# Node-feature table build in the sort stage: direct transposes, two-bank PSUM evacuation, five store columns, work shared by the Scalar and Vector engines

A Trainium2 kernel in raw Bass, reviewed for correctness before it was run.

## The reference

~~~python
import numpy as np
import jax
import jax.numpy as jnp
def _softmax(x, axis=-1):
    return jax.nn.softmax(x, axis=axis)
def _gelu(x):
    return jax.nn.gelu(x, approximate=True)
def _silu(x):
    return jax.nn.silu(x)
def _sigmoid(x):
    return jax.nn.sigmoid(x)
def _layernorm(x, axis=-1, eps=1e-05):
    m = jnp.mean(x, axis=axis, keepdims=True)
    v = jnp.var(x, axis=axis, keepdims=True)
    return (x - m) / jnp.sqrt(v + eps)
def _scatter_add(tgt, idx, src, axis=0):
    return tgt.at[idx].add(src)
def _segment_sum(src, seg, n):
    return jax.ops.segment_sum(src, seg, n)
kernel_name = 'mk_gnn_resnorm_d4_gnn_r32_473abb'
def setup_inputs(seed: int=0):
    np.random.seed(seed)
    _w = jnp.asarray
    def _rec_inputs():
        import jax
        import jax.numpy as jnp
        _gk = jax.random.key(seed)
        x = -0.0006008 + 1.001 * jax.random.normal(jax.random.fold_in(_gk, 1), (3125, 256), jnp.float32)
        src = jax.random.randint(jax.random.fold_in(_gk, 2), (50000,), 0, 3125, jnp.int32)
        dst = jax.random.randint(jax.random.fold_in(_gk, 3), (50000,), 0, 3125, jnp.int32)
        _o = jnp.argsort(dst, stable=True)
        src = src[_o]
        dst = dst[_o]
        edge_type_20 = jax.random.randint(jax.random.fold_in(_gk, 13), (50000,), 0, 20, jnp.int32)
        edge_type_8 = jax.random.randint(jax.random.fold_in(_gk, 14), (50000,), 0, 8, jnp.int32)
        edge_weight1 = jax.random.uniform(jax.random.fold_in(_gk, 15), (50000, 1), jnp.float32, 0.0, 0.999998)
        node_type_4 = jax.random.randint(jax.random.fold_in(_gk, 16), (3125,), 0, 4, jnp.int32)
        return (x, src, dst, edge_type_20, edge_type_8, edge_weight1, node_type_4)
    x, src, dst, edge_type_20, edge_type_8, edge_weight1, node_type_4 = _rec_inputs()
    def _L0_gnn_setup():
        import jax, jax.numpy as jnp
        import numpy as np
        N_NODES = 10000
        N_EDGES = 10000
        NUM_RELS = 20
        IN_FEAT = 256
        OUT_FEAT = 256
        key = jax.random.key(seed)
        k1, k2, k3, k4, k5, k6 = jax.random.split(key, 6)
        h = jax.random.normal(k1, (N_NODES, IN_FEAT), dtype=jnp.float32)
        gain = float(np.sqrt(2.0))
        limit = gain * float(np.sqrt(6.0 / (IN_FEAT + OUT_FEAT)))
        weight = jax.random.uniform(k2, (NUM_RELS, IN_FEAT, OUT_FEAT), dtype=jnp.float32, minval=-limit, maxval=limit)
        norm = jax.random.uniform(k3, (N_EDGES, 1), dtype=jnp.float32)
        edge_src = jax.random.randint(k4, (N_EDGES,), 0, N_NODES, dtype=jnp.int32)
        edge_dst = jax.random.randint(k5, (N_EDGES,), 0, N_NODES, dtype=jnp.int32)
        rel_type = jax.random.randint(k6, (N_EDGES,), 0, NUM_RELS, dtype=jnp.int32)
        return {'h': h, 'weight': weight, 'norm': norm, 'edge_src': edge_src, 'edge_dst': edge_dst, 'rel_type': rel_type}
    _L0_gnn_all = _L0_gnn_setup()
    _L0_gnn_in = {k: v for k, v in _L0_gnn_all.items() if k in ('weight',)}
    del _L0_gnn_all
    def _L1_gnn_setup():
        import jax, jax.numpy as jnp
        import numpy as np
        N_NODES = 10000
        N_EDGES = 10000
        D = 256
        key = jax.random.key(seed)
        k_x, k_w, k_m, k_s, k_d = jax.random.split(key, 5)
        x = jax.random.normal(k_x, (N_NODES, D), dtype=jnp.float32)
        W = jax.random.normal(k_w, (D, D), dtype=jnp.float32)
        M = jax.random.normal(k_m, (D, D), dtype=jnp.float32)
        edge_src = jax.random.randint(k_s, (N_EDGES,), 0, N_NODES, dtype=jnp.int64)
        edge_dst = jax.random.randint(k_d, (N_EDGES,), 0, N_NODES, dtype=jnp.int64)
        return {'x': x, 'W': W, 'M': M, 'edge_src': edge_src, 'edge_dst': edge_dst}
    _L1_gnn_all = _L1_gnn_setup()
    _L1_gnn_in = {k: v for k, v in _L1_gnn_all.items() if k in ('W', 'M')}
    del _L1_gnn_all
    def _L2_gnn_setup():
        import jax, jax.numpy as jnp
        import numpy as np
        N_NODES = 625
        N_EDGES = 10000
        IN_DIM = 256
        OUT_DIM = 256
        N_HEADS = 4
        D_K = OUT_DIM // N_HEADS
        N_NTYPES = 4
        N_RELS = 8
        SQRT_DK = float(np.sqrt(D_K))
        def _typed_matmul(x, W, node_type):
            all_t = jnp.einsum('ni,tio->tno', x, W)
            return all_t[node_type, jnp.arange(x.shape[0])]
        key = jax.random.key(seed)
        ks = jax.random.split(key, 12)
        xav = lambda k, shape, fan: jax.random.normal(k, shape, jnp.float32) * (1.0 / np.sqrt(fan))
        return {'h': jax.random.normal(ks[0], (N_NODES, IN_DIM), jnp.float32), 'k_linears': xav(ks[1], (N_NTYPES, IN_DIM, OUT_DIM), IN_DIM), 'q_linears': xav(ks[2], (N_NTYPES, IN_DIM, OUT_DIM), IN_DIM), 'v_linears': xav(ks[3], (N_NTYPES, IN_DIM, OUT_DIM), IN_DIM), 'a_linears': xav(ks[4], (N_NTYPES, OUT_DIM, OUT_DIM), OUT_DIM), 'relation_att': xav(ks[5], (N_RELS, N_HEADS, D_K, D_K), D_K), 'relation_msg': xav(ks[6], (N_RELS, N_HEADS, D_K, D_K), D_K), 'relation_pri': jnp.ones((N_RELS, N_HEADS), jnp.float32), 'skip': jnp.ones((N_NTYPES,), jnp.float32), 'node_type': jax.random.randint(ks[7], (N_NODES,), 0, N_NTYPES), 'etype': jnp.sort(jax.random.randint(ks[8], (N_EDGES,), 0, N_RELS)), 'row_idx': jax.random.randint(ks[9], (N_EDGES,), 0, N_NODES), 'col_idx': jax.random.randint(ks[10], (N_EDGES,), 0, N_NODES)}
    _L2_gnn_all = _L2_gnn_setup()
    _L2_gnn_in = {k: v for k, v in _L2_gnn_all.items() if k in ('k_linears', 'q_linears', 'v_linears', 'a_linears', 'relation_att', 'relation_msg', 'relation_pri', 'skip')}
    del _L2_gnn_all
    def _L3_gnn_setup():
        import jax, jax.numpy as jnp
        import numpy as np
        N_NODES = 3125
        N_EDGES = 50000
        HIDDEN = 256
        N_LAYERS = 2
        key = jax.random.key(seed)
        k = jax.random.split(key, 7)
        x = jax.random.normal(k[0], (N_NODES, HIDDEN), dtype=jnp.float32)
        edge_index = jax.random.randint(k[1], (2, N_EDGES), 0, N_NODES, dtype=jnp.int64)
        s = 1.0 / np.sqrt(HIDDEN)
        W = jax.random.uniform(k[2], (N_LAYERS, HIDDEN, HIDDEN), jnp.float32, -s, s)
        b = jax.random.uniform(k[3], (N_LAYERS, HIDDEN), jnp.float32, -s, s)
        resW = jax.random.uniform(k[4], (HIDDEN, HIDDEN), jnp.float32, -s, s)
        resb = jax.random.uniform(k[5], (HIDDEN,), jnp.float32, -s, s)
        return {'x': x, 'edge_index': edge_index, 'W': W, 'b': b, 'resW': resW, 'resb': resb}
    _L3_gnn_all = _L3_gnn_setup()
    _L3_gnn_in = {k: v for k, v in _L3_gnn_all.items() if k in ('W', 'b', 'resW', 'resb')}
    del _L3_gnn_all
    return {'x': x, 'src': src, 'dst': dst, 'edge_type_20': edge_type_20, 'edge_type_8': edge_type_8, 'edge_weight1': edge_weight1, 'node_type_4': node_type_4, 'L0_gnn_weight': _L0_gnn_in['weight'], 'L1_gnn_W': _L1_gnn_in['W'], 'L1_gnn_M': _L1_gnn_in['M'], 'L2_gnn_k_linears': _L2_gnn_in['k_linears'], 'L2_gnn_q_linears': _L2_gnn_in['q_linears'], 'L2_gnn_v_linears': _L2_gnn_in['v_linears'], 'L2_gnn_a_linears': _L2_gnn_in['a_linears'], 'L2_gnn_relation_att': _L2_gnn_in['relation_att'], 'L2_gnn_relation_msg': _L2_gnn_in['relation_msg'], 'L2_gnn_relation_pri': _L2_gnn_in['relation_pri'], 'L2_gnn_skip': _L2_gnn_in['skip'], 'L3_gnn_W': _L3_gnn_in['W'], 'L3_gnn_b': _L3_gnn_in['b'], 'L3_gnn_resW': _L3_gnn_in['resW'], 'L3_gnn_resb': _L3_gnn_in['resb']}
def reference(x, src, dst, edge_type_20, edge_type_8, edge_weight1, node_type_4, L0_gnn_weight, L1_gnn_W, L1_gnn_M, L2_gnn_k_linears, L2_gnn_q_linears, L2_gnn_v_linears, L2_gnn_a_linears, L2_gnn_relation_att, L2_gnn_relation_msg, L2_gnn_relation_pri, L2_gnn_skip, L3_gnn_W, L3_gnn_b, L3_gnn_resW, L3_gnn_resb):
    import jax
    import jax.numpy as jnp
    def _L0_gnn_ref(h, weight, norm, edge_src, edge_dst, rel_type):
        import jax, jax.numpy as jnp
        import numpy as np
        N_NODES = 10000
        N_EDGES = 10000
        NUM_RELS = 20
        IN_FEAT = 256
        OUT_FEAT = 256
        h_all = jnp.einsum('ni,rio->nro', h, weight)
        msg = h_all[edge_src, rel_type] * norm
        agg = jax.ops.segment_sum(msg, edge_dst, num_segments=h.shape[0])
        return jax.nn.relu(agg)
    def _L1_gnn_ref(x, W, M, edge_src, edge_dst):
        import jax, jax.numpy as jnp
        import numpy as np
        N_NODES = 10000
        N_EDGES = 10000
        D = 256
        self_term = x @ W
        msg = x @ M
        agg = jax.ops.segment_sum(msg[edge_src], edge_dst, num_segments=x.shape[0])
        return jax.nn.relu(self_term + agg)
    def _L2_gnn_ref(h, k_linears, q_linears, v_linears, a_linears, relation_att, relation_msg, relation_pri, skip, node_type, etype, row_idx, col_idx):
        import jax, jax.numpy as jnp
        import numpy as np
        N_NODES = 625
        N_EDGES = 10000
        IN_DIM = 256
        OUT_DIM = 256
        N_HEADS = 4
        D_K = OUT_DIM // N_HEADS
        N_NTYPES = 4
        N_RELS = 8
        SQRT_DK = float(np.sqrt(D_K))
        def _typed_matmul(x, W, node_type):
            all_t = jnp.einsum('ni,tio->tno', x, W)
            return all_t[node_type, jnp.arange(x.shape[0])]
        n = h.shape[0]
        k = _typed_matmul(h, k_linears, node_type).reshape(n, N_HEADS, D_K)
        q = _typed_matmul(h, q_linears, node_type).reshape(n, N_HEADS, D_K)
        v = _typed_matmul(h, v_linears, node_type).reshape(n, N_HEADS, D_K)
        q_att = jnp.einsum('nhd,rhde->rnhe', q, relation_att)
        v_msg = jnp.einsum('nhd,rhde->rnhe', v, relation_msg)
        aw_q_edge = q_att[etype, col_idx]
        msg_edge = v_msg[etype, row_idx]
        attn_score = jnp.sum(aw_q_edge * k[row_idx], axis=-1)
        score = attn_score * (relation_pri[etype] / SQRT_DK)
        m = jax.ops.segment_max(score, col_idx, num_segments=n)
        ex = jnp.exp(score - m[col_idx])
        denom = jax.ops.segment_sum(ex, col_idx, num_segments=n)
        alpha = ex / denom[col_idx]
        agg = jax.ops.segment_sum(alpha[..., None] * msg_edge, col_idx, num_segments=n)
        agg = agg.reshape(n, OUT_DIM)
        out = _typed_matmul(agg, a_linears, node_type)
        out = jax.nn.sigmoid(skip)[node_type][:, None] * out
        return out
    def _L3_gnn_ref(x, edge_index, W, b, resW, resb):
        import jax, jax.numpy as jnp
        import numpy as np
        N_NODES = 3125
        N_EDGES = 50000
        HIDDEN = 256
        N_LAYERS = 2
        N = x.shape[0]
        loop = jnp.arange(N, dtype=edge_index.dtype)
        src = jnp.concatenate([edge_index[0], loop])
        dst = jnp.concatenate([edge_index[1], loop])
        ew = jnp.ones(src.shape[0], dtype=x.dtype)
        deg = jax.ops.segment_sum(ew, dst, num_segments=N)
        dis = jnp.where(deg > 0, jax.lax.rsqrt(jnp.where(deg > 0, deg, 1.0)), 0.0)
        norm = dis[src] * ew * dis[dst]
        for l in range(W.shape[0]):
            x_res = x
            h = x @ W[l]
            msg = norm[:, None] * h[src]
            agg = jax.ops.segment_sum(msg, dst, num_segments=N) + b[l]
            x = jax.nn.relu(agg + x_res @ resW + resb)
        return x
    edge_index = jnp.stack([src, dst])
    x = _layernorm(x + _L0_gnn_ref(x, L0_gnn_weight, edge_weight1, src, dst, edge_type_20), axis=-1)
    x = _layernorm(x + _L1_gnn_ref(x, L1_gnn_W, L1_gnn_M, src, dst), axis=-1)
    x = _layernorm(x + _L2_gnn_ref(x, L2_gnn_k_linears, L2_gnn_q_linears, L2_gnn_v_linears, L2_gnn_a_linears, L2_gnn_relation_att, L2_gnn_relation_msg, L2_gnn_relation_pri, L2_gnn_skip, node_type_4, edge_type_8, src, dst), axis=-1)
    x = _layernorm(x + _L3_gnn_ref(x, edge_index, L3_gnn_W, L3_gnn_b, L3_gnn_resW, L3_gnn_resb), axis=-1)
    return x
_drawn_inputs = setup_inputs
def setup_inputs(seed=0):
    import zlib
    import numpy as np
    out = dict(_drawn_inputs(seed))
    spreads = {'L2_gnn_relation_pri': (1.0, 0.2), 'L2_gnn_skip': (1.0, 0.6)}
    factors = {}
    for name, (base, spread) in spreads.items():
        noise = np.random.default_rng([zlib.crc32(name.encode()), seed]).standard_normal(out[name].shape)
        drawn = base * np.exp(spread * noise) if base else spread * noise
        out[name] = jnp.asarray(drawn.astype(out[name].dtype))
    for name, factor in factors.items():
        out[name] = (out[name] * factor).astype(out[name].dtype)
    return out
~~~

## The kernel before

This version passed the check below.

Parts that the change does not touch are left out, as marked.

~~~python
from contextlib import ExitStack
import concourse.bass as bass
from concourse import mybir
F32 = mybir.dt.float32
I32 = mybir.dt.int32
BF16 = mybir.dt.bfloat16
I16 = mybir.dt.int16
U16 = mybir.dt.uint16
U8 = mybir.dt.uint8
F16 = mybir.dt.float16
F32R = mybir.dt.float32r
ALU = mybir.AluOpType
ACT = mybir.ActivationFunctionType
AX = mybir.AxisListType
P = 128
NODES = 3125
EDGES = 50000
D = 256
HEADS = 4
DK = D // HEADS
RELS20 = 20
RELS8 = 8
NTYPES = 4
SQRT_DK = 8.0
EPS = 1e-5
NT = -(-NODES // P)
LAST = NODES - (NT - 1) * P
ROWS = NT * P
EJ = -(-EDGES // P)
SPAN = 7
QUARTERS = -(-NT // SPAN)
CELL = SPAN * P
CELL_BITS = 10
CELLS = NT * QUARTERS
KEYS = CELLS + 1
PAD_DST = (NT + 1) * P - 1
SORT_PARTS = 12
TILES = 2 * -(-EDGES // (2 * P))
USED = -(-EDGES // P)
PAIRS = TILES // 2
WINDOWS = NT + 1
ITEMS = PAIRS + NT - 1
UNROLL = 4
RING = 16
LAST_PAIRS = PAIRS % RING
SLOTS = RING + LAST_PAIRS
RELEASE_LAG = 4
FIRST = 32
SPREADS = 8
assert ITEMS % UNROLL == 0 and USED == EJ
ACCW = D + HEADS + 1
SORT_COLS = -(-EJ // SORT_PARTS)
CELL_ITEMS = USED + CELLS - 1
GROUPS = NT + NTYPES - 1
CELL_BANK = 4
REC = 8
F_ROW20, F_SRC, F_ROW8, F_DST, F_WEIGHT = range(5)
NO_DST = 4000.0
BIG = 2.0 ** 127
# ... lines 60 to 64 left out
def sems(ctx, nc, stage, *names):
    return [ctx.enter_context(nc.semaphore(f"{stage}_{n}")) for n in names]
# ... lines 67 to 87 left out
class NodeSort:
    def __init__(self, ctx, nc, m, a):
        sb = lambda name, shape, dt=F32: ctx.enter_context(nc.sbuf_tensor(f"kinds_{name}", shape, dt))
# ... lines 91 to 121 left out
    def vector(self, dve, step):
        m, nc = self.m, self.nc
        K = NTYPES
# ... lines 125 to 155 left out
        W = K + 1
# ... lines 157 to 187 left out
def sort_and_relation_table(nc, m, a):
    with ExitStack() as ctx:
        def sb(name, shape, dt=F32):
            return ctx.enter_context(nc.sbuf_tensor(name, shape, dt))
# ... lines 192 to 215 left out
        item_n = sb("item_n", [1, ITEMS], I32)
        edges_f = sb("edges_f", [1, 6, WINDOWS])
        edges_n = sb("edges_n", [1, 3, WINDOWS], I32)
        rec = sb("rec", [P, EJ, REC])
        pos_i = sb("pos_i", [P, 2, SORT_COLS], I32)
        lane_i = sb("lane_i", [P, 2, SORT_COLS], I32)
        lane = sb("lane", [P, 2, 2, SORT_COLS])
        slots = sb("slots", [P, EJ], I32)
        w20 = sb("w20", [P, 2, RELS20 * D])
        xs = sb("xs0", [P, 2, D])
        xt = sb("xt0", [P, 2, P])
        half = RELS20 * D // 2
        tb = sb("tb0", [P, 2, half])
        (inputs, edges_in, x_in, x_zero, w_in, chain, counted, totals, weighed, placed, slots_ready,
         rec_zero, rec_ready, xs_ready, turned, xt_ready, product, emptied, based, columned, spread_cells) = sems(
            ctx, nc, "sort", "inputs", "edges_in", "x_in", "x_zero", "w_in", "chain", "counted",
            "totals", "weighed", "placed", "slots_ready", "rec_zero", "rec_ready",
            "xs_ready", "turned", "xt_ready", "product", "emptied", "based", "columned", "spread_cells")
        nodes = NodeSort(ctx, nc, m, a)
        scattered = m.scattered
        stored = sems(ctx, nc, "sort", "stored0", "stored1")
        m.spent += (inputs, edges_in, x_in, x_zero, w_in, chain, counted, totals, weighed, placed, slots_ready,
                      rec_zero, rec_ready, xs_ready, turned, xt_ready, product, emptied, based, columned, spread_cells,
                      *stored)
        block = ctx.enter_context(nc.Block(no_gpsimd_drain=True))
        GROUPS20 = RELS20 * D // 512
        HG = GROUPS20 // 2
        table = m.table20.rearrange("(n r) d -> n (r d)", r=RELS20)
        BURST = 8
        def bursts_before(j):
            whole = j // BURST
            return [sum(min(BURST, EJ - g * BURST) for g in range(b, whole, 2)) for b in (0, 1)]
        @block.sync
        def _(sp):
            sp.dma_start(dst_i[:, :], a.dst).then_inc(edges_in, 16)
            sp.dma_start(src_i[:, :], a.src).then_inc(edges_in, 16)
            sp.dma_start(r20_i[:, :], a.rel20).then_inc(inputs, 16)
            sp.dma_start(r8_i[:, :], a.rel8).then_inc(inputs, 16)
            sp.dma_start(weight[:, :], a.weight).then_inc(inputs, 16)
            nodes.sync(sp)
            sp.wait_ge(x_zero, 1)
            sp.dma_start(m.x[:, 0:NT - 1, :], a.x[0:(NT - 1) * P, :].rearrange("(t p) d -> p t d", p=P)).then_inc(x_in, 16)
            sp.dma_start(m.x[0:LAST, NT - 1, :], a.x[(NT - 1) * P:NODES, :]).then_inc(x_in, 16)
            for r in range(RELS20):
                sp.dma_start(w20[:, :, r * D:(r + 1) * D], a.w20[r].rearrange("(k p) d -> p k d", p=P)).then_inc(w_in, 16)
            def store(t, h):
                sp.dma_start(table[t * P:(t + 1) * P, h * half:(h + 1) * half], tb[:, h, :]).then_inc(stored[h], 16)
            for t in range(NT):
                for h in (0, 1):
                    sp.wait_ge(emptied, t * GROUPS20 + (h + 1) * HG)
                    store(t, h)
            sent = [sum(min(BURST, EJ - g * BURST) for g in range(b, -(-EJ // BURST), 2)) for b in (0, 1)]
            for h in (0, 1):
                sp.wait_ge(stored[h], 16 * NT)
                sp.wait_ge(scattered[h], 16 * sent[h])
        @block.gpsimd
        def _(pool):
            nc.gpsimd.memset(least[:, :, :], 0.0).then_inc(weighed, 1)
            nc.gpsimd.memset(rec[:, :, :], 0.0).then_inc(rec_zero, 1)
            pool.wait_ge(rec_ready, 5)
            for j in range(EJ):
                if j % SORT_COLS == 0:
                    pool.wait_ge(slots_ready, j // SORT_COLS + 1)
# ... lines 279 to 283 left out
                    in_=rec[:, j, :], in_offset=None).then_inc(scattered[b], 16)
        @block.scalar
        def _(act):
            act.wait_ge(edges_in, 32)
            act.wait_ge(inputs, 48)
            act.wait_ge(rec_zero, 1)
            nc.scalar.activation(rec[:, :, F_SRC], src_i[:, :], ACT.Copy).then_inc(rec_ready, 1)
            nc.scalar.activation(rec[:, :, F_WEIGHT], weight[:, :], ACT.Copy).then_inc(rec_ready, 1)
            nc.scalar.activation(rec[:, :, F_DST], dst_i[:, :], ACT.Copy).then_inc(rec_ready, 1)
            def load(t):
                if t >= 2:
                    act.wait_ge(turned, t - 1)
                nc.scalar.activation(xs[:, t % 2, :], m.x[:, t, :], ACT.Copy).then_inc(xs_ready, 1)
            def node_tile(t, first, last):
                act.wait_ge(turned, t + 1)
                if not first:
                    act.wait_ge(product, t * GROUPS20)
                nc.scalar.activation(xt[:, :, :], bank(m, 6, 0, D).rearrange("p (k n) -> p k n", k=2),
                                     ACT.Copy).then_inc(xt_ready, 1)
                if not last:
                    load(t + 1)
                for g in range(GROUPS20):
                    if not first and g % HG == 0:
                        act.wait_ge(stored[g // HG], t * 16)
                    act.wait_ge(product, t * GROUPS20 + g + 1)
                    nc.scalar.activation(tb[:, g // HG, (g % HG) * 512:(g % HG + 1) * 512], bank(m, g % 6, 0, 512),
                                         ACT.Copy).then_inc(emptied, 1)
            act.wait_ge(x_in, 32)
            load(0)
            for t in range(NT):
                node_tile(t, t == 0, t == NT - 1)
        @block.tensor
        def _(pe):
            def node_tile(t, first):
                pe.wait_ge(xs_ready, t + 1)
                for k in (0, 1):
                    mm = pe.transpose(bank(m, 6, k * P, (k + 1) * P), xs[:, t % 2, k * P:(k + 1) * P], m.ident[:, :])
                mm.then_inc(turned, 1)
                pe.wait_ge(xt_ready, t + 1)
                for g in range(GROUPS20):
                    if g >= 6:
                        pe.wait_ge(emptied, t * GROUPS20 + g - 5)
                    elif not first and g == 0:
                        pe.wait_ge(emptied, t * GROUPS20)
                    for k in (0, 1):
                        mm = pe.matmul(bank(m, g % 6, 0, 512), xt[:, k, :], w20[:, k, g * 512:(g + 1) * 512],
                                       start=(k == 0), stop=(k == 1))
                    mm.then_inc(product, 1)
            pe.wait_ge(counted, 1)
            pe.matmul(bank(m, 7, 0, KEYS), m.lower[:, :], small[:, 0, 0:KEYS], start=True, stop=True)
            pe.matmul(bank(m, 7, 128, 128 + KEYS), m.ones[:, :], small[:, 0, 0:KEYS], start=True, stop=True).then_inc(totals, 1)
            pe.wait_ge(w_in, 16 * RELS20)
            for t in range(NT):
                node_tile(t, t == 0)
            pe.wait_ge(emptied, NT * GROUPS20)
            pe.wait_ge(based, 1)
            pe.matmul(m.ps[0:KEYS, 7, 256:257], cell_f[:, 3, 0:KEYS], m.ones[0:1, 0:1], start=True, stop=True)
            pe.matmul(m.ps[0:KEYS, 7, 260:261], cell_f[:, 5, 0:KEYS], m.ones[0:1, 0:1], start=True, stop=True).then_inc(columned, 1)
            pe.wait_ge(based, 2)
            pe.matmul(bank(m, 0, 0, CELL_ITEMS), weights[0:KEYS, 0, :], late[0:KEYS, :], start=True, stop=True)
            pe.matmul(bank(m, 1, 0, CELL_ITEMS), weights[0:KEYS, 1, :], late[0:KEYS, :], start=True,
                      stop=True).then_inc(spread_cells, 1)
            nodes.tensor(pe)
        @block.vector
        def _(dve):
# ... lines 349 to 394 left out
            dve.wait_ge(inputs, 48)
            dve.wait_ge(rec_zero, 1)
            nc.vector.scalar_tensor_tensor(rec[:, :, F_ROW20], src_i[:, :], float(RELS20), r20_i[:, :],
                                           ALU.mult, ALU.add).then_inc(rec_ready, 1)
            nc.vector.scalar_tensor_tensor(rec[:, :, F_ROW8], src_i[:, :], float(RELS8), r8_i[:, :],
                                           ALU.mult, ALU.add).then_inc(rec_ready, 1)
            for h in range(1, SORT_PARTS):
                place(h)
            W = WINDOWS
# ... lines 404 to 445 left out
            C = CELLS
# ... lines 447 to 452 left out
            step(nc.vector.tensor_tensor(held[:, 0:C], after[:, 1:C + 1], first[:, 0:C], ALU.subtract))
            step(nc.vector.tensor_scalar(held[:, 0:C], held[:, 0:C], 1.0, None, ALU.max))
            step(nc.vector.memset(base, 0.0))
            step(nc.vector.memset(jump, 0.0))
            step(nc.vector.tensor_tensor_scan(base[:, 1:C + 1], held[:, 0:C], held[:, 0:C], 0.0, ALU.add, ALU.max))
            step(nc.vector.tensor_copy(m.cell_through[:, :], base[:, 1:C + 1]))
            step(nc.vector.tensor_tensor(skew[:, 0:C], first[:, 0:C], base[:, 0:C], ALU.subtract))
            step(nc.vector.tensor_tensor(jump[:, 1:C], skew[:, 0:C - 1], skew[:, 1:C], ALU.subtract))
            dve.sem_inc(based, 1)
            dve.wait_ge(columned, 1)
            step(nc.vector.tensor_copy(cell_by[0:KEYS, 0:1], m.ps[0:KEYS, 7, 256:257]))
            step(nc.vector.tensor_copy(cell_by[0:KEYS, 1:2], m.ps[0:KEYS, 7, 260:261]))
            step(nc.vector.tensor_scalar(weights[0:KEYS, 0, :], m.rowid[0:KEYS, :].to_broadcast([KEYS, P]), 0.5, None, ALU.is_ge))
            step(nc.vector.tensor_copy(weights[0:KEYS, 1, :], cell_by[0:KEYS, 1:2].to_broadcast([KEYS, P])))
            step(nc.vector.memset(late, 1.0))
            step(nc.vector.memset(many, 0.0))
            step(nc.vector.tensor_tensor_scan(m.cell_tile[:, :], late, many, -1.0, ALU.add, ALU.max))
            step(nc.vector.tensor_scalar(late[0:KEYS, :], m.cell_tile[0:KEYS, :], cell_by[0:KEYS, 0:1], None, ALU.is_ge))
            dve.sem_inc(based, 1)
            dve.wait_ge(spread_cells, 1)
            step(nc.vector.tensor_tensor(m.cell_tile[:, :], m.cell_tile[:, :], bank(m, 1, 0, CELL_ITEMS), ALU.subtract))
            step(nc.vector.tensor_scalar(m.cell_tile[:, :], m.cell_tile[:, :], float(USED - 1), None, ALU.min))
# ... lines 475 to 508 left out
I_SLOT, I_NEED, I_WIN = range(3)
def edge_buffers(ctx, nc, m, stage):
    m.g = ctx.enter_context(nc.sbuf_tensor(f"{stage}_g", [P, 2 * SLOTS, D], F32))
    m.onehot = ctx.enter_context(nc.sbuf_tensor(f"{stage}_onehot", [P, 2 * UNROLL, P], F32))
# ... lines 513 to 530 left out
class ItemRegisters:
    SETS = 6
    def __init__(self, eng, m, stage, lo=I_SLOT, hi=I_WIN + 1):
        self.eng, self.m, self.lo, self.hi = eng, m, lo, hi
        self.sets = [[eng.alloc_register(f"{stage}_item{b}_{r}") for r in range(lo, hi)] for b in range(self.SETS)]
# ... lines 536 to 547 left out
    def free(self):
        for held in self.sets:
            for r in held:
                self.eng.free_register(r)
def gather_all(pool, m, table, rows, ahead_of=None, rest_ready=None):
    for p in range(PAIRS):
        if rest_ready is not None and 2 * p == FIRST:
# ... lines 555 to 595 left out
class ItemColumns:
    PARTS = [(b, min(P, TILES - b * P)) for b in range(-(-TILES // P))]
    def __init__(self, ctx, nc, m):
        sb = lambda name, shape: ctx.enter_context(nc.sbuf_tensor(name, shape, F32))
# ... lines 600 to 622 left out
    def scalar(self, act):
        m, nc = self.m, self.nc
        act.wait_ge(self.turned, 1)
        for f in (0, 1):
# ... lines 627 to 629 left out
            b, n = self.PARTS[-1]
            nc.scalar.activation(self.flat[0:n, f, b, :], m.ps[0:n, 4 + f, b * P:(b + 1) * P], ACT.Copy).then_inc(self.copied, 1)
        act.wait_ge(self.placed, 2)
        nc.scalar.activation(m.low[:, :], bank(m, 7, 0, 2 * ITEMS), ACT.Copy).then_inc(self.lowered, 1)
# ... lines 634 to 650 left out
class TileSort:
    GROUP = 32
    SPREAD, OUT = (3, 4, 5), (6, 7)
    def __init__(self, ctx, nc, m, stage, count):
        sb = lambda name, shape, dt=F32: ctx.enter_context(nc.sbuf_tensor(f"{stage}_{name}", shape, dt))
# ... lines 656 to 672 left out
    def spread_key(self, pe, i):
        m = self.m
        if i < self.count:
            if i >= 3:
                pe.wait_ge(self.ranked, i - 2)
            pe.transpose(bank(m, self.SPREAD[i % 3], 0, P), m.tile_key[:, i:i + 1].to_broadcast([P, P]),
                         m.ident[:, :]).then_inc(self.spread, 1)
    def rank_tile(self, dve, i):
        m, nc = self.m, self.nc
# ... lines 682 to 739 left out
class SortedColumns:
    PART = 2 * ITEMS // 4
    def __init__(self, ctx, nc, m, sorter):
        sb = lambda name, shape: ctx.enter_context(nc.sbuf_tensor(name, shape, F32))
# ... lines 744 to 748 left out
        m.spent += [self.turned, self.copied, self.found, self.moved, self.rows_turned, self.rows_copied, self.stored]
    def turn(self, pe):
        m = self.m
        groups = -(-self.sorter.count // self.sorter.GROUP)
# ... lines 753 to 771 left out
    def move(self, dve):
        m, nc = self.m, self.nc
        dve.wait_ge(self.found, 1)
        nc.vector.tensor_tensor(m.near_s[:, :], bank(m, 5, 0, 2 * ITEMS), m.low[:, :], ALU.subtract).then_inc(self.moved, 1)
    def copy(self, act):
        m, nc = self.m, self.nc
        act.wait_ge(self.turned, 1)
        whole = ItemColumns.PARTS[-1][0]
        b, n = ItemColumns.PARTS[-1]
        nc.scalar.activation(self.flat[:, 0:whole, :], bank(m, 4, 0, whole * P).rearrange("p (b e) -> p b e", e=P),
                             ACT.Copy).then_inc(self.copied, 1)
        nc.scalar.activation(self.flat[0:n, b, :], m.ps[0:n, 4, b * P:(b + 1) * P], ACT.Copy).then_inc(self.copied, 1)
    def store(self, act):
        m, nc = self.m, self.nc
        n = self.PART
# ... lines 787 to 790 left out
        for b in range(4):
            nc.scalar.dma_start(m.dst_rows[b * n * P:(b + 1) * n * P].rearrange("(t e) -> t e", e=P),
                                self.rows[0:n, b, :]).then_inc(self.stored, 16)
        act.wait_ge(self.stored, 64)
def aggregate_relations(nc, m):
    with ExitStack() as ctx:
# ... lines 797 to 802 left out
        BANKS = 3
# ... lines 804 to 868 left out
class CellRegisters:
    SETS = 6
    def __init__(self, eng, m):
        self.eng, self.m = eng, m
        self.sets = [[eng.alloc_register(f"cell{b}_{r}") for r in range(2)] for b in range(self.SETS)]
# ... lines 874 to 885 left out
class CellBuild:
    HOTS, KEPT, HALF, BATCH = 4, 3, CELL // 2, 4
    PARTS = ItemColumns.PARTS
    CODE, TURN, FIND, MOVE, BEGIN = 3, 6, 9, 11, 13
    PADDED = -(-CELL_ITEMS // BATCH) * BATCH
    def __init__(self, ctx, nc, m):
        sb = lambda name, shape, dt=F32: ctx.enter_context(nc.sbuf_tensor(f"cells_{name}", shape, dt))
# ... lines 893 to 923 left out
    def count(self, pool):
        self.nc.gpsimd.iota(self.ids_i, [[1, CELL]], base=0, channel_multiplier=0).then_inc(self.counted, 1)
    def store(self, eng, issue, b):
        w, q = divmod(b, QUARTERS)
        eng.wait_ge(self.kept_ready, b + 1)
        issue.dma_start(self.m.cells[w, :, q * CELL:q * CELL + self.width(b)],
                        self.kept[:, b % self.KEPT, 0:self.width(b)]).then_inc(self.stored[b % self.KEPT], 16)
    def stored_all(self, eng):
        for k in range(self.KEPT):
            eng.wait_ge(self.stored[k], 16 * len(range(k, CELLS, self.KEPT)))
    def begin_tensor(self, pe, i):
        m = self.m
# ... lines 936 to 964 left out
    def scalar(self, act):
# ... lines 966 to 969 left out
        for f in (0, 1):
            nc.scalar.activation(self.rows[:, f, 0:whole, :], bank(m, 4 + f, 0, whole * P).rearrange("p (b e) -> p b e", b=whole),
                                 ACT.Copy).then_inc(self.copied, 1)
            nc.scalar.activation(self.rows[0:n, f, b, :], m.ps[0:n, 4 + f, b * P:(b + 1) * P], ACT.Copy).then_inc(self.copied, 1)
        zeros = m.zero[:, :].rearrange("p (o c) -> p o c", o=1).to_broadcast([P, 2, self.HALF])
        both = lambda b: m.ps[:, CELL_BANK + b % 2 * 2:CELL_BANK + b % 2 * 2 + 2, 0:self.HALF]
        act.wait_ge(self.found, 1)
        nc.scalar.activation(self.low_of[:, 0:CELL_ITEMS], bank(m, 7, 0, CELL_ITEMS), ACT.Copy).then_inc(self.columned, 1)
        act.wait_ge(self.columned, 1)
        act.wait_ge(self.moved, 1)
        for b in (0, 1):
# ... lines 981 to 987 left out
        for b in range(CELLS):
            if b >= self.KEPT:
                act.wait_ge(self.stored[b % self.KEPT], 16 * (b // self.KEPT))
            act.wait_ge(self.multiplied, act.snap(reg[b % 3], min_val=1, max_val=CELL_ITEMS))
            nc.scalar.activation(self.kept[:, b % self.KEPT, :].rearrange("p (k c) -> p k c", k=2), both(b),
# ... lines 993 to 1003 left out
    def begin_vector(self, dve, i):
# ... lines 1005 to 1035 left out
        if i == self.MOVE:
            dve.wait_ge(self.found, 1)
            nc.vector.tensor_tensor(self.code_of, bank(m, 6, 0, CELL_ITEMS), m.cell_low[:, :], ALU.subtract).then_inc(self.moved, 1)
            dve.wait_ge(self.moved, 1)
            dve.wait_ge(self.columned, 1)
    def vector(self, dve, i):
        m, nc, B = self.m, self.nc, self.BATCH
# ... lines 1043 to 1053 left out
class CellRing:
    GROUP = 5
    WIDE = GROUP * P
    PER = NT // GROUP
    def __init__(self, ctx, nc, m, stage, slots):
        self.nc, self.m, self.slots = nc, m, slots
        self.a = ctx.enter_context(nc.sbuf_tensor(f"{stage}_cells", [P, slots, self.WIDE], F32R))
# ... lines 1061 to 1063 left out
    def load(self, sp, w):
        for c in range(self.PER):
# ... lines 1066 to 1069 left out
            sp.dma_start(self.a[:, k, :].bitcast(F32),
                         self.m.cells[w, :, c * self.WIDE:(c + 1) * self.WIDE]).then_inc(self.loaded[k], 16)
    def multiply(self, pe, w, g, banks, last):
        c, at = divmod(g, self.GROUP)
        n = w * self.PER + c
# ... lines 1075 to 1084 left out
def convolve(nc, m):
    BANKS, PER, LAG = (0, 1, 2), 17, 4
    with ExitStack() as ctx:
# ... lines 1088 to 1095 left out
        END = -(-(USED + LAG) // PER)
# ... lines 1097 to 1154 left out
def gcn_layer(nc, m, a, layer, source, out=None):
    BANKS, TURNS, PRODUCTS = (0, 1, 2), (3, 4), (5, 6)
    hidden = layer == 0
    with ExitStack() as ctx:
        old = take_spent(m) if hidden else []
        def sb(name, shape, dt=F32):
            return ctx.enter_context(nc.sbuf_tensor(f"gcn{layer}_{name}", shape, dt))
# ... lines 1162 to 1170 left out
        block = ctx.enter_context(nc.Block(no_gpsimd_drain=True))
        def store(sp, t):
            n = min(P, NODES - t * P)
            sp.wait_ge(norm.normed, t + 1)
            sp.dma_start(out[t * P:t * P + n, :], m.x[0:n, t, :]).then_inc(stored, 16)
        @block.sync
        def _(sp):
# ... lines 1178 to 1183 left out
            if not hidden:
                for t in range(NT - 9, NT):
                    store(sp, t)
                sp.wait_ge(stored, 16 * NT)
        @block.tensor
        def _(pe):
            def main(w):
# ... lines 1191 to 1195 left out
                pe.matmul(bank(m, BANKS[w % 3], 0, 2 * D), m.own[:, :], m.parts[:, w, :], start=False,
                          stop=True).then_inc(ring.summed, 1)
            def turn(w):
                pe.wait_ge(joined, w + 1)
                if w >= 2:
                    pe.wait_ge(xt_ready, 2 * w - 2)
                for f, rows in enumerate((agg[:, w % 2, :], source[:, w, :])):
                    for k in (0, 1):
# ... lines 1204 to 1206 left out
            def multiply(w):
                pe.wait_ge(xt_ready, 2 * w + 2)
                if w >= 2:
                    pe.wait_ge(kept, w - 1)
# ... lines 1211 to 1225 left out
        def _(act):
            for t in range(NT):
                nc.scalar.activation(m.parts[:, t, 0:D], m.acc[:, t, 0:D], ACT.Copy).then_inc(split, 1)
            def halve(w):
# ... lines 1230 to 1232 left out
                nc.scalar.activation(half[:, w % 2, :], bank(m, BANKS[w % 3], 0, D), ACT.Copy,
                                     scale=m.dis[:, w:w + 1]).then_inc(halved, 1)
            def keep_turned(w):
                act.wait_ge(turned, w + 1)
                if w >= 2:
                    act.wait_ge(product, w - 1)
                for f, func in enumerate((ACT.Copy, ACT.Copy if hidden else ACT.Relu)):
                    nc.scalar.activation(xt[:, w % 2, f, :, :], bank(m, TURNS[w % 2], f * D, (f + 1) * D)
                                         .rearrange("p (k n) -> p k n", k=2), func).then_inc(xt_ready, 1)
            def rescale(w):
                act.wait_ge(kept, w + 1)
# ... lines 1244 to 1254 left out
        def _(dve):
            def join(w):
# ... lines 1257 to 1259 left out
                nc.vector.scalar_tensor_tensor(agg[:, w % 2, :], bank(m, BANKS[w % 3], D, 2 * D), m.dis[:, w:w + 1],
                                               half[:, w % 2, :], ALU.mult, ALU.add).then_inc(joined, 1)
                dve.wait_ge(joined, w + 1)
                dve.sem_inc(ring.taken, 1)
# ... lines 1264 to 1284 left out
def attention_scores(ctx, nc, m, near_rep, repeated):
    BATCH = 16
    BEST = (7, 4)
    batches = [range(lo, min(lo + BATCH, ITEMS)) for lo in range(0, ITEMS, BATCH)]
    def sb(name, shape, dt=F32):
        return ctx.enter_context(nc.sbuf_tensor(name, shape, dt))
# ... lines 1291 to 1327 left out
    def tensor(pe):
# ... lines 1329 to 1331 left out
        for i in range(total):
# ... lines 1333 to 1341 left out
            if i in near_at:
# ... lines 1343 to 1348 left out
                pe.transpose(m.ps[0:n * HEADS, 5, 0:P], near_rep[:, c * HEADS:(c + n) * HEADS],
                             m.ident[:, :]).then_inc(near_turned, 1)
            if i in turn_at:
                b = turn_at[i]
# ... lines 1353 to 1355 left out
                pe.transpose(m.ps[0:2 * HEADS * len(items), 5, 0:P],
                             m.scores[:, items[0]:items[-1] + 1, :].rearrange("p i f -> p (i f)"),
                             m.ident[:, :]).then_inc(score_turned, 1)
            if i in back_at:
                b = back_at[i]
                n = 2 * HEADS * len(batches[b])
                pe.wait_ge(top_ready, b + 1)
                if b >= 1:
                    pe.wait_ge(topx_ready, b + 1)
                pe.transpose(bank(m, 6, 0, n), tops[0:n, b % 2, :], m.ident[0:n, 0:n]).then_inc(top_turned, 1)
            k = i - lag
            if 0 <= k < ITEMS:
# ... lines 1368 to 1380 left out
    def scalar(act):
# ... lines 1382 to 1385 left out
        for i in range(total):
            if i + SPREADS - 2 < ITEMS:
                spread_rows(act, nc, m, dst_bc, i + SPREADS - 2, spread_ready, loaded)
            if i - 1 in near_at:
# ... lines 1390 to 1392 left out
                if b >= 2:
                    act.wait_ge(stepped, b - 1)
                nc.scalar.activation(near_t[0:n, b % 2, :], m.ps[0:n, 5, 0:P], ACT.Copy).then_inc(near_copied, 1)
            if i - 1 in back_at:
                b = back_at[i - 1]
# ... lines 1398 to 1514 left out
def attention_sum(ctx, nc, m, scores_released, maxed):
    def sb(name, shape, dt=F32):
        return ctx.enter_context(nc.sbuf_tensor(name, shape, dt))
# ... lines 1518 to 1527 left out
    ACT_HEADS = (2, 3)
# ... lines 1529 to 1635 left out
def attention_edges(nc, m, a):
    with ExitStack() as ctx:
        near_rep = ctx.enter_context(nc.sbuf_tensor("near_rep", [P, 2 * ITEMS * HEADS], F32))
# ... lines 1639 to 1706 left out
class Projection:
    TURNS, PRODUCTS, OWN, SLOTS = (0, 1), (2, 3, 4), (5, 6), 3
    def __init__(self, ctx, nc, m, stage, weight, own):
        sb = lambda name, shape: ctx.enter_context(nc.sbuf_tensor(f"{stage}_{name}", shape, F32))
# ... lines 1711 to 1716 left out
    def load(self, sp):
        for f, weight in enumerate((self.weight, self.own)):
            sp.dma_start(self.w[:, f, :, :], weight.rearrange("(k p) d -> p k d", p=P)).then_inc(self.weights_in, 16)
    def turn(self, pe, t, src, ready):
        if 0 <= t < NT:
            pe.wait_ge(ready, t + 1)
            if t >= 2:
                pe.wait_ge(self.xt_ready, t - 1)
            for k in (0, 1):
                mm = pe.transpose(bank(self.m, self.TURNS[t % 2], k * P, (k + 1) * P),
                                  src[:, t, k * P:(k + 1) * P], self.m.ident[:, :])
            mm.then_inc(self.turned, 1)
    def keep_turned(self, act, t):
        if 0 <= t < NT:
            act.wait_ge(self.turned, t + 1)
            if t >= self.SLOTS:
                act.wait_ge(self.product, t - self.SLOTS + 1)
            self.nc.scalar.activation(self.xt[:, t % self.SLOTS, :, :], bank(self.m, self.TURNS[t % 2], 0, D)
                                      .rearrange("p (k n) -> p k n", k=2), ACT.Copy).then_inc(self.xt_ready, 1)
    def multiply(self, pe, t):
        if 0 <= t < NT:
            if t == 0:
                pe.wait_ge(self.weights_in, 32)
            pe.wait_ge(self.xt_ready, t + 1)
            if t >= 3:
                pe.wait_ge(self.rest, t - 2)
# ... lines 1743 to 1803 left out
def attention_tables(nc, m, a):
    with ExitStack() as ctx:
        old = take_spent(m)
        def sb(name, shape, dt=F32):
            return ctx.enter_context(nc.sbuf_tensor(name, shape, dt))
# ... lines 1809 to 1835 left out
        PARTS = ((0, 2), (2, 6), (6, 11), (11, 18), (18, NT))
        G = GROUPS
        @block.sync
        def _(sp):
# ... lines 1840 to 1855 left out
            for j in (0, 1):
                sp.wait_ge(stored[j], 16 * G)
            for b in (0, 1):
                sp.wait_ge(q_slots[b], 16 * (G // 2))
# ... lines 1860 to 1862 left out
        def _(pool):
            nc.gpsimd.memset(m.acc[:, :, :], 0.0).then_inc(m.cleared, 1)
            pool.wait_ge(into_ready, 1)
            for i in range(G):
# ... lines 1867 to 1870 left out
                for j in (0, 1):
                    pool.wait_ge(even, 4 * i + 2 * j + 2)
                    pool.wait_ge(odd, 4 * i + 2 * j + 2)
                    pool.indirect_dma_start(out=tables[j], out_offset=where,
                                            in_=tb[:, j, :, :].rearrange("p r d -> p (r d)"),
                                            in_offset=None).then_inc(stored[j], 16)
        @block.tensor
        def _(pe):
# ... lines 1879 to 1891 left out
            def load(i):
                pe.load([regs[i % 3]], m.groups[0:1, i, 1:2])
            def turn(i):
                pe.wait_ge(picked, i + 1)
                if i >= 1:
                    pe.wait_ge(xt_ready, i)
                for k in (0, 1):
                    mm = pe.transpose(bank(m, 0, k * P, (k + 1) * P), xc[:, i % 2, k * P:(k + 1) * P], m.ident[:, :])
                mm.then_inc(turned, 1)
            def by_type(i):
                kind = pe.snap(regs[i % 3], min_val=0, max_val=NTYPES - 1)
                pe.wait_ge(xt_ready, i + 1)
                if i >= 1:
                    pe.wait_ge(kv_ready, i)
# ... lines 1906 to 1945 left out
            for r in regs:
                pe.free_register(r)
        def to_table(eng, copy, i, half, done):
            for g in range(half, 8, 2):
                j, h = g // HEADS, g % HEADS
                if i >= 1:
                    eng.wait_ge(stored[j], i * 16)
                eng.wait_ge(product, i * 8 + g + 1)
                copy(tb[:, j, :, h * DK:(h + 1) * DK], bank(m, 4 + g % 4, 0, 512).rearrange("p (r e) -> p r e", r=RELS8)).then_inc(done, 1)
        @block.scalar
        def _(act):
            copy = lambda o, i: nc.scalar.activation(o, i, ACT.Copy)
            act.wait_ge(marks_turned, 1)
            copy(flat[:, :, :], m.ps[0:NT, 0, 0:2 * P].rearrange("p (f n) -> p f n", f=2)).then_inc(marks_flat, 1)
            regs = [act.alloc_register(f"group_tile{k}") for k in range(3)]
            def load(i):
                if i < G:
                    act.load([regs[i % 3]], m.groups[0:1, i, 0:1])
            def pick(i):
                if i < G:
# ... lines 1966 to 1968 left out
                    if i >= 2:
                        act.wait_ge(turned, i - 1)
                    copy(xc[:, i % 2, :], window(xs, act.snap(regs[i % 3], min_val=0, max_val=NT - 1))).then_inc(picked, 1)
            def keep_kv(i):
                if i < G:
                    act.wait_ge(typed, i + 1)
                    if i >= 2:
                        act.wait_ge(kv_turned, i - 1)
                    copy(kv[:, i % 2, :], bank(m, 1, 0, 512)).then_inc(kv_ready, 1)
            for i in range(3):
                load(i)
# ... lines 1980 to 1982 left out
            for i in range(G):
                act.wait_ge(kv_turned, i + 1)
                if i >= 2:
                    act.wait_ge(product, 8 * (i - 1))
                copy(kvt[:, i % 2, :, :], bank(m, 3, 0, 512).rearrange("p (c n) -> p c n", c=4)).then_inc(kvt_ready, 1)
                pick(i + 2)
                load(i + 3)
# ... lines 1990 to 1994 left out
        def _(dve):
# ... lines 1996 to 2019 left out
            def columns(i):
                dve.wait_ge(turned, i + 1)
                if i >= 2:
                    dve.wait_ge(typed, i - 1)
                nc.vector.tensor_copy(xt[:, i % 2, :, :], bank(m, 0, 0, D).rearrange("p (k n) -> p k n", k=2)).then_inc(xt_ready, 1)
            def keep_q(i):
                if i < G:
# ... lines 2027 to 2038 left out
def attention_output(nc, m, a):
    with ExitStack() as ctx:
        def sb(name, shape, dt=F32):
            return ctx.enter_context(nc.sbuf_tensor(name, shape, dt))
# ... lines 2043 to 2152 left out
def four_graph_layers(nc, a, out):
    with ExitStack() as ctx:
        def sb(name, shape, dt=F32):
            return ctx.enter_context(nc.sbuf_tensor(name, shape, dt))
# ... lines 2157 to 2179 left out
        m.iota_i = early.enter_context(nc.sbuf_tensor("iota_i", [P, P], I32))
        m.lower = early.enter_context(nc.sbuf_tensor("lower", [P, P], F32))
        m.item_ids = early.enter_context(nc.sbuf_tensor("item_ids", [1, ITEMS], F32))
        m.ps = ctx.enter_context(nc.psum_tensor("ps", [P, 8, 512], F32))
        m.records = nc.dram_tensor("records", (P * USED, REC), F32, kind="Internal").ap()
        m.table20 = nc.dram_tensor("table20", (ROWS * RELS20, D), F32, kind="Internal").ap()
        m.dst_rows = nc.dram_tensor("dst_rows", (ITEMS * 2 * P,), F32, kind="Internal").ap()
        m.cells = nc.dram_tensor("cells", (NT, P, ROWS), F32, kind="Internal").ap()
        m.sorted_x = nc.dram_tensor("sorted_x", (ROWS, D), F32, kind="Internal").ap()
        m.sorted_marks = nc.dram_tensor("sorted_marks", (ROWS, 2), F32, kind="Internal").ap()
        m.q_rows = nc.dram_tensor("q_rows", (ROWS + GROUPS * P, D), F32, kind="Internal").ap()
        m.table8k = nc.dram_tensor("table8k", ((ROWS + GROUPS * P) * RELS8, D), F32, kind="Internal").ap()
        m.table8v = nc.dram_tensor("table8v", ((ROWS + GROUPS * P) * RELS8, D), F32, kind="Internal").ap()
# ... lines 2193 to 2198 left out
        with ExitStack() as c2:
            made, = sems(c2, nc, "ids", "made")
            m.spent.append(made)
            ids_i = c2.enter_context(nc.sbuf_tensor("ids_i", [1, ITEMS], I32))
# ... lines 2203 to 2230 left out
        m.near_s = c5.enter_context(nc.sbuf_tensor("near_s", [P, 2 * ITEMS], F32))
        m.dst_s = c5.enter_context(nc.sbuf_tensor("dst_s", [P, TILES], F32))
        with ExitStack() as c3:
            m.rec = c3.enter_context(nc.sbuf_tensor("rec_all", [P, TILES, REC], F32))
            m.heavy = c3.enter_context(nc.sbuf_tensor("heavy", [P, 2 * ITEMS], F32))
            reload_records(nc, m)
            m.pick = c3.enter_context(nc.sbuf_tensor("pick", [P, 4, 2 * ITEMS], F32))
            m.low = c3.enter_context(nc.sbuf_tensor("low", [P, 2 * ITEMS], F32))
            m.tile_key = c3.enter_context(nc.sbuf_tensor("tile_key", [P, TILES], F32))
            aggregate_relations(nc, m)
            with ExitStack() as c4:
                m.parts = c4.enter_context(nc.sbuf_tensor("conv_parts", [P, NT, 2 * D], F32R))
# ... lines 2243 to 2245 left out
        m.scores = c5.enter_context(nc.sbuf_tensor("scores", [P, ITEMS, 2 * HEADS], F32))
# ... lines 2247 to 2254 left out
_INS = {
# ... lines 2256 to 2261 left out
def kernel(**inputs):
# ... lines 2263 to 2267 left out
    for short, name in _INS.items():
# ... lines 2269 to 2274 left out
        a.__dict__[short] = nc.dram_tensor(f"in_{short}", v.shape, mybir.dt.from_np(v.dtype), kind="ExternalInput").ap()
    out = nc.dram_tensor("out_x", (NODES, D), F32, kind="ExternalOutput").ap()
# ... lines 2277 to 2280 left out
~~~

## The change

The stage that multiplies every node tile by the twenty relation weights now transposes `m.x` directly, without staging it through `xs`. It evacuates products two PSUM banks at a time as 1024-wide pieces. Each tile's transposed operand is double-buffered, and the next tile is turned in the middle of the current one so that the Tensor engine does not stall at tile edges. The Scalar engine evacuates the first 14 tiles and the Vector engine, once its sort work is done, takes the other 11. Each of the five table columns gets its own store semaphore.

~~~diff
--- before.py
+++ after.py
@@ -221,26 +221,40 @@
         lane_i = sb("lane_i", [P, 2, SORT_COLS], I32)
         lane = sb("lane", [P, 2, 2, SORT_COLS])
         slots = sb("slots", [P, EJ], I32)
         w20 = sb("w20", [P, 2, RELS20 * D])
-        xs = sb("xs0", [P, 2, D])
-        xt = sb("xt0", [P, 2, P])
-        half = RELS20 * D // 2
-        tb = sb("tb0", [P, 2, half])
+        xt = sb("xt0", [P, 2, 2, P])
+        tb = sb("tb0", [P, RELS20 * D // 1024, 1024])
         (inputs, edges_in, x_in, x_zero, w_in, chain, counted, totals, weighed, placed, slots_ready,
-         rec_zero, rec_ready, xs_ready, turned, xt_ready, product, emptied, based, columned, spread_cells) = sems(
+         rec_zero, rec_ready, turned, xt_ready, product, emptied, based, columned, spread_cells) = sems(
             ctx, nc, "sort", "inputs", "edges_in", "x_in", "x_zero", "w_in", "chain", "counted",
             "totals", "weighed", "placed", "slots_ready", "rec_zero", "rec_ready",
-            "xs_ready", "turned", "xt_ready", "product", "emptied", "based", "columned", "spread_cells")
+            "turned", "xt_ready", "product", "emptied", "based", "columned", "spread_cells")
         nodes = NodeSort(ctx, nc, m, a)
         scattered = m.scattered
-        stored = sems(ctx, nc, "sort", "stored0", "stored1")
+        WIDES = RELS20 * D // 1024
+        stored = sems(ctx, nc, "sort", *(f"stored{g}" for g in range(WIDES)))
         m.spent += (inputs, edges_in, x_in, x_zero, w_in, chain, counted, totals, weighed, placed, slots_ready,
-                      rec_zero, rec_ready, xs_ready, turned, xt_ready, product, emptied, based, columned, spread_cells,
+                      rec_zero, rec_ready, turned, xt_ready, product, emptied, based, columned, spread_cells,
                       *stored)
         block = ctx.enter_context(nc.Block(no_gpsimd_drain=True))
-        GROUPS20 = RELS20 * D // 512
-        HG = GROUPS20 // 2
+        PAIRS_OF_BANKS, TURN_AT, BY_ACT = 3, 2, 14
+        def keep_turned(eng, copy, t):
+            eng.wait_ge(turned, t + 1)
+            if t >= 2:
+                eng.wait_ge(product, (t - 1) * WIDES)
+            copy(xt[:, t % 2, :, :], bank(m, 6, 0, D).rearrange("p (k n) -> p k n", k=2)).then_inc(xt_ready, 1)
+        def keep_rows(eng, copy, tiles):
+            for t in tiles:
+                for g in range(WIDES):
+                    n = t * WIDES + g
+                    if t >= 1:
+                        eng.wait_ge(stored[g], t * 16)
+                    eng.wait_ge(product, n + 1)
+                    b = 2 * (n % PAIRS_OF_BANKS)
+                    copy(tb[:, g, :].rearrange("p (b c) -> p b c", b=2), m.ps[:, b:b + 2, :]).then_inc(emptied, 1)
+                    if g == TURN_AT and t + 1 < NT:
+                        keep_turned(eng, copy, t + 1)
         table = m.table20.rearrange("(n r) d -> n (r d)", r=RELS20)
         BURST = 8
         def bursts_before(j):
             whole = j // BURST
@@ -257,17 +271,16 @@
             sp.dma_start(m.x[:, 0:NT - 1, :], a.x[0:(NT - 1) * P, :].rearrange("(t p) d -> p t d", p=P)).then_inc(x_in, 16)
             sp.dma_start(m.x[0:LAST, NT - 1, :], a.x[(NT - 1) * P:NODES, :]).then_inc(x_in, 16)
             for r in range(RELS20):
                 sp.dma_start(w20[:, :, r * D:(r + 1) * D], a.w20[r].rearrange("(k p) d -> p k d", p=P)).then_inc(w_in, 16)
-            def store(t, h):
-                sp.dma_start(table[t * P:(t + 1) * P, h * half:(h + 1) * half], tb[:, h, :]).then_inc(stored[h], 16)
             for t in range(NT):
-                for h in (0, 1):
-                    sp.wait_ge(emptied, t * GROUPS20 + (h + 1) * HG)
-                    store(t, h)
+                for g in range(WIDES):
+                    sp.wait_ge(emptied, t * WIDES + g + 1)
+                    sp.dma_start(table[t * P:(t + 1) * P, g * 1024:(g + 1) * 1024], tb[:, g, :]).then_inc(stored[g], 16)
+            for g in range(WIDES):
+                sp.wait_ge(stored[g], 16 * NT)
             sent = [sum(min(BURST, EJ - g * BURST) for g in range(b, -(-EJ // BURST), 2)) for b in (0, 1)]
             for h in (0, 1):
-                sp.wait_ge(stored[h], 16 * NT)
                 sp.wait_ge(scattered[h], 16 * sent[h])
         @block.gpsimd
         def _(pool):
             nc.gpsimd.memset(least[:, :, :], 0.0).then_inc(weighed, 1)
@@ -289,54 +302,43 @@
             act.wait_ge(rec_zero, 1)
             nc.scalar.activation(rec[:, :, F_SRC], src_i[:, :], ACT.Copy).then_inc(rec_ready, 1)
             nc.scalar.activation(rec[:, :, F_WEIGHT], weight[:, :], ACT.Copy).then_inc(rec_ready, 1)
             nc.scalar.activation(rec[:, :, F_DST], dst_i[:, :], ACT.Copy).then_inc(rec_ready, 1)
-            def load(t):
-                if t >= 2:
-                    act.wait_ge(turned, t - 1)
-                nc.scalar.activation(xs[:, t % 2, :], m.x[:, t, :], ACT.Copy).then_inc(xs_ready, 1)
-            def node_tile(t, first, last):
-                act.wait_ge(turned, t + 1)
-                if not first:
-                    act.wait_ge(product, t * GROUPS20)
-                nc.scalar.activation(xt[:, :, :], bank(m, 6, 0, D).rearrange("p (k n) -> p k n", k=2),
-                                     ACT.Copy).then_inc(xt_ready, 1)
-                if not last:
-                    load(t + 1)
-                for g in range(GROUPS20):
-                    if not first and g % HG == 0:
-                        act.wait_ge(stored[g // HG], t * 16)
-                    act.wait_ge(product, t * GROUPS20 + g + 1)
-                    nc.scalar.activation(tb[:, g // HG, (g % HG) * 512:(g % HG + 1) * 512], bank(m, g % 6, 0, 512),
-                                         ACT.Copy).then_inc(emptied, 1)
-            act.wait_ge(x_in, 32)
-            load(0)
-            for t in range(NT):
-                node_tile(t, t == 0, t == NT - 1)
+            copy = lambda o, i: nc.scalar.activation(o, i, ACT.Copy)
+            keep_turned(act, copy, 0)
+            keep_rows(act, copy, range(BY_ACT))
         @block.tensor
         def _(pe):
-            def node_tile(t, first):
-                pe.wait_ge(xs_ready, t + 1)
+            def turn(t):
+                if t >= 1:
+                    pe.wait_ge(xt_ready, t)
                 for k in (0, 1):
-                    mm = pe.transpose(bank(m, 6, k * P, (k + 1) * P), xs[:, t % 2, k * P:(k + 1) * P], m.ident[:, :])
+                    mm = pe.transpose(bank(m, 6, k * P, (k + 1) * P), m.x[:, t, k * P:(k + 1) * P], m.ident[:, :])
                 mm.then_inc(turned, 1)
+            def node_tile(t):
                 pe.wait_ge(xt_ready, t + 1)
-                for g in range(GROUPS20):
-                    if g >= 6:
-                        pe.wait_ge(emptied, t * GROUPS20 + g - 5)
-                    elif not first and g == 0:
-                        pe.wait_ge(emptied, t * GROUPS20)
-                    for k in (0, 1):
-                        mm = pe.matmul(bank(m, g % 6, 0, 512), xt[:, k, :], w20[:, k, g * 512:(g + 1) * 512],
-                                       start=(k == 0), stop=(k == 1))
+                for g in range(WIDES):
+                    n = t * WIDES + g
+                    if n >= PAIRS_OF_BANKS:
+                        pe.wait_ge(emptied, n - PAIRS_OF_BANKS + 1)
+                    b = 2 * (n % PAIRS_OF_BANKS)
+                    for h in (0, 1):
+                        c = (2 * g + h) * 512
+                        for k in (0, 1):
+                            mm = pe.matmul(bank(m, b + h, 0, 512), xt[:, t % 2, k, :], w20[:, k, c:c + 512],
+                                           start=(k == 0), stop=(k == 1))
                     mm.then_inc(product, 1)
+                    if g == TURN_AT and t + 1 < NT:
+                        turn(t + 1)
             pe.wait_ge(counted, 1)
             pe.matmul(bank(m, 7, 0, KEYS), m.lower[:, :], small[:, 0, 0:KEYS], start=True, stop=True)
             pe.matmul(bank(m, 7, 128, 128 + KEYS), m.ones[:, :], small[:, 0, 0:KEYS], start=True, stop=True).then_inc(totals, 1)
+            pe.wait_ge(x_in, 32)
+            turn(0)
             pe.wait_ge(w_in, 16 * RELS20)
             for t in range(NT):
-                node_tile(t, t == 0)
-            pe.wait_ge(emptied, NT * GROUPS20)
+                node_tile(t)
+            pe.wait_ge(emptied, NT * WIDES)
             pe.wait_ge(based, 1)
             pe.matmul(m.ps[0:KEYS, 7, 256:257], cell_f[:, 3, 0:KEYS], m.ones[0:1, 0:1], start=True, stop=True)
             pe.matmul(m.ps[0:KEYS, 7, 260:261], cell_f[:, 5, 0:KEYS], m.ones[0:1, 0:1], start=True, stop=True).then_inc(columned, 1)
             pe.wait_ge(based, 2)
@@ -458,8 +460,10 @@
             step(nc.vector.tensor_copy(m.cell_through[:, :], base[:, 1:C + 1]))
             step(nc.vector.tensor_tensor(skew[:, 0:C], first[:, 0:C], base[:, 0:C], ALU.subtract))
             step(nc.vector.tensor_tensor(jump[:, 1:C], skew[:, 0:C - 1], skew[:, 1:C], ALU.subtract))
             dve.sem_inc(based, 1)
+            dve.wait_ge(emptied, BY_ACT * WIDES)
+            keep_rows(dve, nc.vector.tensor_copy, range(BY_ACT, NT))
             dve.wait_ge(columned, 1)
             step(nc.vector.tensor_copy(cell_by[0:KEYS, 0:1], m.ps[0:KEYS, 7, 256:257]))
             step(nc.vector.tensor_copy(cell_by[0:KEYS, 1:2], m.ps[0:KEYS, 7, 260:261]))
             step(nc.vector.tensor_scalar(weights[0:KEYS, 0, :], m.rowid[0:KEYS, :].to_broadcast([KEYS, P]), 0.5, None, ALU.is_ge))
~~~

## The check

The check is the build for the chip, then a run in the instruction-level simulator with its race detector on. The run must end, and the outputs must be finite and agree with the reference within bounds. The ways it can end:

A. it passes
B. a data race: two accesses to the same memory (SBUF, PSUM or DRAM) that nothing orders, a PSUM bank conflict among them
C. a semaphore race: a wait that different increments can meet, or an increment or clear that is not ordered with a wait and can change what the wait sees
D. deadlock or hang: instructions wait on each other for ever, whether the build finds the cycle, the simulator stops, or the run times out
E. NaN or inf turns up in an output or on the way
F. wrong values: finite, but they differ from the reference by more than the check allows
G. a read of memory that was never written or still holds another tile's data, or an access out of bounds
H. the build refuses the kernel: no space, an operand or instruction that the hardware rules do not allow, or a check of the builder such as low-precision accumulation
I. the chip stops the program with an error

## The review, before the run

The numbers are `NT` = 25, `WIDES` = 5120/1024 = 5, 125 pieces in all, `BY_ACT` = 14, and a handover at piece 70.

**Product banks 0–5.** Piece n uses banks `2 * (n % 3)` and the next one. PE refills a pair after `pe.wait_ge(emptied, n - PAIRS_OF_BANKS + 1)`, so n−2 evacuations are done, which covers piece n−3, the last user of that pair. The reader waits for `product` at n+1. That increment sits on the last of four matmuls, and PE finishes matmuls in order. Each bank has its own closed `start`/`stop` group. Safe.

**Bank 6.** `turn(t)` waits for `xt_ready` at t, so the copy of tile t−1 has left the bank. The copy waits for `turned` at t+1. Nothing else shown uses bank 6 during the loop. The totals and the later column matmuls are in bank 7, as before.

**`xt` slots.** Slot `t % 2` last served tile t−2, whose matmuls end at product (t−1)·5. That is exactly `eng.wait_ge(product, (t - 1) * WIDES)`. Tiles 0 and 1 are first uses. Safe.

**`tb` and the stores.** Piece (t, g) is written after `stored[g]` reaches 16t. Its store is issued after `emptied` reaches 5t+g+1. Only one DMA is therefore in flight per `stored[g]`, so partial increments of two transfers cannot mix. SP drains all five at 16·25 before the block ends.

**Handover, the place that deserves the least trust.** `emptied` and `xt_ready` now have two incrementing engines.
- For `emptied`, DVE first executes `dve.wait_ge(emptied, BY_ACT * WIDES)`, that is 70, the whole of ACT's count. No threshold up to 70 can be met by DVE.
- For `xt_ready`, ACT provides 1 to 15, because at t=13 it also keeps tile 14. DVE's first is number 16, behind `turned` ≥ 16. PE issues `turn(15)` only after waiting for `xt_ready` ≥ 15. The chain is ordered explicitly.
- DVE's first write to `xt` slot 1 (tile 15) waits for product 70, past tile 13.
- DVE's first writes to `tb` wait for `stored[g]` at 224, past ACT's last piece in that column.

**Progress.** PE turns tile t+1 after its g=2 matmuls. The evacuating engine keeps that tile after its g=2 copy. PE needs it only at the next tile. Pieces 3 and 4 need only earlier copies. DVE raises `based` to 1 before taking rows. PE uses it only after `emptied` reaches 125, and DVE waits for `columned` only after its last copy. DVE's earlier sort work needs PE only for `totals`, which PE sends before any node tile. The before version already ran all tiles ahead of `columned`. No cycle.

**`m.x` as PE operand.** `pe.wait_ge(x_in, 32)` covers both loads. SP issued them after `x_zero`, so the padding rows of the last tile (53 to 127) are ordered through SP. SP loads `m.x` with a plain, non-casting DMA from the input, so its dtype matches `ident` and bank 6. The last ACT reader of `m.x` in this block is gone.

**Layout.** Bank b+h holds weight columns `(2 * g + h) * 512`. The copy puts it in `tb[:, g, h*512:...]`, and the store writes columns g·1024 onward. This matches the old table.

**Rules and space.** Each matmul output stays within one bank at 512 fp32. Only reads span two banks; the Trainium skill (Advanced Engine Details and Errata) allows one instruction to read several banks, and `CellBuild` already does so on ACT. `tb` stays 20 KiB per partition, `xs` frees 2 KiB and `xt` grows by 1 KiB. The unpacked semaphore names match, 20 to 20. The net cost is two semaphores. The full allocation across stages is not visible, which leaves a small doubt.

**Numerics.** The same fp32 products are summed over the same two k halves, and the copies are plain.

Chances: A 0.91, B 0.02, C 0.02, D 0.015, E 0.002, F 0.01, G 0.003, H 0.018, I 0.002.

Forecast: A

## The result

The version passed the check. It also gave the right result on a Trainium2 chip.

## Why

The version passed the check with the race detector on, and it gave the right result on a Trainium2 chip. The detector found no unordered access in that run. Which lines order the accesses is read from the code, and none of the slips below was run.

**Handover of `emptied`.** Scalar evacuates tiles 0 to 13, which are pieces 0 to 69. Vector evacuates tiles 14 to 24, which are pieces 70 to 124. Both raise `emptied`, and PE and SP read its value as "all pieces below this number are out". `dve.wait_ge(emptied, BY_ACT * WIDES)` is a wait for 70, Scalar's whole share, so the count stays in piece order.

Without that line the other waits would not be enough. PE issues piece 70 once `emptied` is 68, when pieces 0 to 67 are out. Vector's `stored[0]` wait at 224 concerns piece 65 and the earlier pieces of that column. Vector could then evacuate piece 70 before Scalar finished piece 68 and raise the count to 69. That would let PE start piece 71 in the bank pair of piece 68, since 71 % 3 and 68 % 3 are both 2.

**Handover of `xt_ready`.** Scalar makes increments 1 to 15, because at tile 13 it also keeps tile 14. Vector's first is number 16 and waits for `turned` at 16. PE reaches that only in `turn(15)`, after `pe.wait_ge(xt_ready, t)` with t = 15. The two engines' increments cannot mix.

**`xt`.** Tile t+1 is kept after the g = 2 copy of tile t, while pieces 3 and 4 of tile t still need their operand. The second slot, `xt[:, t % 2, :, :]`, makes this legal. The slot being overwritten belonged to tile t−1, whose matmuls are all counted by `eng.wait_ge(product, (t - 1) * WIDES)` as called for tile t+1. With the old single slot, this early copy could overwrite an operand still in use.

**Bank 6.** The transpose of tile t waits for `xt_ready` at t, so the previous copy has left the bank. The copy waits for `turned` at t+1.

**Banks 0 to 5.** PE reuses a pair after `pe.wait_ge(emptied, n - PAIRS_OF_BANKS + 1)`. That means pieces up to n−3 are out, and piece n−3 is the last user of the pair. A threshold one lower would permit a write during the read.

**`tb` and its stores.** Column g is rewritten for tile t after `stored[g]` is 16t, and SP stores it after `emptied` is 5t+g+1. At most one DMA per semaphore is in flight. One semaphore shared by all five columns would lose this: the Trainium skill (DMA: Bandwidth & Descriptors) states that two DMAs in flight on one semaphore can fill each other's count.

**`m.x` read by PE.** `pe.wait_ge(x_in, 32)` replaces the wait Scalar used to make. SP waits for `x_zero` before the loads, so the padding rows are ordered too.

**Progress.** On Vector, `dve.sem_inc(based, 1)` stands before `keep_rows`, and the wait for `columned` stands after it. On PE, the wait for `emptied` at 125 stands before the wait for `based` and the matmul that raises `columned`. Of PE's work, Vector's rows therefore need only what comes before that wait in PE's order.

The evidence does not settle whether the change is faster, nor how far PE waits at tile 14 for Vector's sort work to end.

## On a chip

A simulator pass does not by itself show every timing of two engines on one PSUM bank, or of a DMA's sixteen partial increments, that a chip can produce; the skill pages on PSUM and on DMA describe those hazards. Here the chip run also gave the right result, and the waits followed above order the accesses they concern whatever the timing. Nothing shown covers further chip runs.

## The review in hindsight

The forecast was right. The deciding step was the handover count: "No threshold up to 70 can be met by DVE", together with the matching chain for `xt_ready`, where Scalar's 15 increments were counted to include tile 14. Those are the two semaphores that gained a second incrementing engine, and the review closed each with a line.

Two points were thinner. "DVE's earlier sort work needs PE only for `totals`" was stated as fact, although much of that Vector code is left out above; it should have been marked as an inference from the order of PE's own code.

The review also gave the `xt` wait as the thing that protects the slot. Inside `keep_rows`, the earlier `eng.wait_ge(product, n + 1)` already exceeds that threshold, so the line adds no ordering there. The conclusion that the slot is safe still stands.

## What to carry to other kernels

When a change lets a second engine raise a counting semaphore whose value is read as "all pieces below this number are out", check that it waits for the first engine's whole share before its first increment, or that a chain through the consumer orders the two. Otherwise a threshold can be met by the wrong piece. When an operand is prepared earlier than before, count which uses of the old contents are still to come and see whether the slots cover them. For buffers stored by DMA and rewritten while other stores are in flight, keep one semaphore per buffer in flight.
